# A change to a kernel

A Trainium2 kernel in raw Bass. Each change is traced through the code before it is run; then its result is given, and at the end why.

## The inputs

From the reference program:

~~~python
kernel_name = 'mk_conv_attn_hybrid_d2_conv_nchw128_bec5f7'
~~~

The reference program's inputs, by name, type and shape:

~~~text
x: float32 [32, 128, 32, 32]
L0_conv_weight: float32 [128, 128, 3, 3]
L0_conv_bias: float32 [128]
L1_attn_rx_theta: float32 [8]
L1_attn_ry_theta: float32 [8]
L1_attn_w_comb: float32 [128, 128]
L1_attn_b_comb: float32 [128]
L1_attn_w1: float32 [512, 8]
L1_attn_b1: float32 [512]
L1_attn_w2: float32 [128, 512]
L1_attn_b2: float32 [128]
L1_attn_g1: float32 [128]
L1_attn_beta1: float32 [128]
L1_attn_g2: float32 [128]
L1_attn_beta2: float32 [128]
L1_ffn_router_w: float32 [128, 8]
L1_ffn_router_b: float32 [8]
L1_ffn_expert_w: float32 [8, 128, 128]
L1_ffn_expert_b: float32 [8, 128]
~~~

## The kernel

This version passes the check below. Parts that the changes do not touch are left out, as marked.

~~~python
import math
from contextlib import ExitStack
import numpy as np
import concourse.bass as bass
from concourse import mybir
F32 = mybir.dt.float32
F16 = mybir.dt.float16
BF16 = mybir.dt.bfloat16
I32 = mybir.dt.int32
ALU = mybir.AluOpType
ACT = mybir.ActivationFunctionType
AX = mybir.AxisListType
IMAGES, C, SIDE, TOKENS = 32, 128, 32, 1024
PADDED = SIDE + 2
GROUP_CHANNELS = 4
BLOCKS = TOKENS // 128
HALF = TOKENS // 2
HEADS, D = 16, 8
QUADS = HEADS // 4
FEATURES, HIDDEN, CHUNKS = 8, 512, 4
PARTS = 3
STACK = PARTS * PARTS * FEATURES
EXPERTS, CHOSEN = 8, 2
GROUPS = QUADS * 2 * BLOCKS
PAIRS = 2 * GROUPS
RING = 6
STRIP = 32
SPLIT = 1024.0
SCORE_SCALE = 1.0 / (math.sqrt(D) * SPLIT * SPLIT)
DATA_SCALE = 512.0
WEIGHT_SCALE = 2.0 ** 14
TINY = 1e-30
EXPONENT_BITS = 0x7F800000
PAIR_PRODUCTS = ((0, 0), (0, 1), (1, 0))
ROUND = 1.5 * 2.0 ** 23
TURN_HI = 6.28125
TURN_LO = 2.0 * math.pi - 6.28125
HALF_SINE = (0.7071067781556869, -0.029462767169504807, 0.00036827228376790403,
             -2.1886103953064436e-06, 7.195782692868076e-09)
EPS = 1e-5
FIRST, LAST = -3, IMAGES + 1
OFFSET = {"pre": 3, "conv": 2, "keys": 1, "attend": 0, "finish": -1, "tail": -2}
STEADY_FIRST, STEADY_END, UNROLL, BODIES = 2, IMAGES - 3, 3, 9
# ... lines 44 to 63 left out
JOBS = schedule()
TOGETHER = (1, 3, 5, 7, 9, 17, 19, 25, 27, 29, 32, 34, 50)
IN_PARTS = ("conv", "combine", "project")
CONV_PARTS = ((0, 4, 7, 11, 14, 18, 21, 24, 27), (0, 4, 8, 12, 16, 20, 24, 27))
PROJECT_PARTS = (0, 4, 8, 12, 16)
def is_whole(kind, i, j):
    parts = {"conv": len(CONV_PARTS[i % 2]) - 1, "combine": 2, "project": len(PROJECT_PARTS) - 1}
    return j == parts.get(kind, j + 1) - 1
def banks_in(stages):
    return 1 if "attend" in stages else 4
def numbered(stages):
    out, number = [], 0
    for group, stage, kind, i, j in JOBS:
        if stage in stages:
            out.append((group, stage, kind, i, j, number))
            number += is_whole(kind, i, j)
    return out, number
def stages_of(step):
    if not isinstance(step, int):
        return tuple(OFFSET)
    return tuple(stage for stage, ahead in OFFSET.items() if 0 <= step + ahead < IMAGES)
START = [(-3, ("pre",)), (-2, ("conv",)), (-1, ("keys",)), (-2, ("pre",)), (-1, ("conv",)), (-1, ("pre",))]
SEQUENCE = START + [(step, stages_of(step)) for step in range(LAST + 1)]
def before(step, stages, count):
    if isinstance(step, int):
        return sum(count(of) for _, of in SEQUENCE[:SEQUENCE.index((step, stages))])
    each = count(stages)
    return step * each + (before(STEADY_FIRST, stages, count) - STEADY_FIRST * each)
def conv_hybrid(nc, x, conv_w, conv_b, group_mean, identity, theta, ry, w_comb, b_comb, w1, b1, w2, b2,
                g1, beta1, g2, beta2, router_w, router_b, expert_w, expert_b, earlier, out):
    ctx = ExitStack()
    with ctx:
        def sb(name, shape, dtype=F32):
            return ctx.enter_context(nc.sbuf_tensor(name, shape, dtype))
        def sem(name):
            return ctx.enter_context(nc.semaphore(name))
# ... lines 100 to 149 left out
        key_rows, query_rows = ([nc.dram_tensor(f"{name}_rows{n}", (2 * 128, TOKENS), F16, kind="Internal").ap()
# ... lines 151 to 165 left out
        offset1_bias = sb("offset1_bias", [128, C])
        feature_angle = sb("feature_angle", [128, BLOCKS, FEATURES])
        feature_turns = sb("feature_turns", [128, BLOCKS, FEATURES])
        feature_cos = sb("feature_cos", [128, BLOCKS, FEATURES])
        feature = sb("feature", [128, BLOCKS, FEATURES])
        feature_part = sb("feature_part", [128, PARTS, BLOCKS, FEATURES], BF16)
        feature_stack = sb("feature_stack", [128, BLOCKS, PARTS, PARTS, FEATURES], BF16)
        feature_t = sb("feature_t", [STACK, TOKENS], BF16)
        hidden = sb("hidden", [128, CHUNKS, HALF])
        gated = hidden[:].rearrange("p (n j) t -> p n j t", n=2)
        w_hidden_rest = scratch[0:FEATURES, 0, :].rearrange("p (a f) -> p a f", a=2)
        w_hidden_part = scratch[0:FEATURES, 1:3, :].rearrange("p a f -> p (a f)").bitcast(BF16) \
            [:, 0:PARTS * HIDDEN].rearrange("p (a f) -> p a f", a=PARTS)
        projected = attended
        normed2 = sb("normed2", [128, BLOCKS, C])
        normed3_halves = normed2[:].rearrange("p a c -> p (a c)").bitcast(F16).rearrange("p (v t) -> p v t", v=2)
        x2 = sb("x2", [128, BLOCKS, C])
        normed3, normed3_t = context, context_t
        logits_wide = sb("logits_wide", [128, BLOCKS, STRIP])
# ... lines 185 to 192 left out
        gates_unscaled = sb("gates_unscaled", [128, BLOCKS, EXPERTS])
# ... lines 194 to 198 left out
        mixed = x2
# ... lines 200 to 204 left out
        scores = [ctx.enter_context(nc.psum_tensor(f"scores{n}", [128, 2 * HALF], F32)) for n in range(3)]
        sums_acc = ctx.enter_context(nc.psum_tensor("sums_acc", [128, HALF], F32))
        bank = ctx.enter_context(nc.psum_tensor("bank", [128, HALF], F32))
        def bank_of(stages, number):
            place = number % banks_in(stages)
            return bank[:, :] if place == 0 else scores[(place - 1) // 2][:, (place - 1) % 2 * HALF:((place - 1) % 2 + 1) * HALF]
# ... lines 211 to 216 left out
        job_ready = sem("job_ready")
        job_taken = sem("job_taken")
# ... lines 219 to 230 left out
        normed_ready, normed_biased = sem("normed_ready"), sem("normed_biased")
        angle_ready = sem("angle_ready")
        halves_ready = sem("halves_ready")
        normed1_ready, x1_scaled, x1_bias_ready = sem("normed1_ready"), sem("x1_scaled"), sem("x1_bias_ready")
        normed2_ready, x2_ready = sem("normed2_ready"), sem("x2_ready")
        feature_ready = sem("feature_ready")
        normed3_ready, normed3_split = sem("normed3_ready"), sem("normed3_split")
        below_ready, weight_ready = sem("below_ready"), sem("weight_ready")
        gates_ready, gate_parts_ready = sem("gates_ready"), sem("gate_parts_ready")
        mixed_ready = sem("mixed_ready")
        image_stored = sem("image_stored")
        vector_step = sem("vector_step")
        pool_step = sem("pool_step")
        conv_loads = [(raw_conv, conv_w), (ident[:], identity)]
        expert_loads = [(raw_expert, expert_w)] + \
            [(raw_bias[STRIP * n:STRIP * (n + 1), :], expert_b[0:4 * EXPERTS, 0:4, :].rearrange("r a c -> r (a c)"))
             for n in range(3)]
        loads = [(bias_conv, conv_b.rearrange("c one -> one c").broadcast_to([128, C])),
                 (shift, theta), (ry_angle[:, 0, :], ry), (bias_combine, b_comb),
# ... lines 250 to 254 left out
        FILLS, PREPARED = 8, 3
        MOVES = 4
        def everywhere(row):
            return row[:, :].unsqueeze(1).broadcast_to([128, BLOCKS // 2, row.shape[1]])
        def blocks_of(half):
            return slice(4 * half, 4 * half + 4)
        def job_counter(step, stages):
            jobs, _ = numbered(stages)
            base = before(step, stages, lambda of: numbered(of)[1])
            where = {(kind, i, j): number for _, _, kind, i, j, number in jobs}
            return jobs, base, where
        def wait(engine, semaphore, value):
            if not isinstance(value, int) or value > 0:
                engine.wait_ge(semaphore, value)
        def steps(engine, body):
            first_loop, end_loop = (SEQUENCE.index((step, stages_of(step))) for step in (STEADY_FIRST, STEADY_END))
            for step, stages in SEQUENCE[1:first_loop]:
                body(step, step % UNROLL, stages)
            with engine.Fori(STEADY_FIRST, STEADY_END - BODIES + 1, BODIES) as first:
                for n in range(BODIES):
                    body(first + n, (STEADY_FIRST + n) % UNROLL, tuple(OFFSET))
            for step, stages in SEQUENCE[end_loop:]:
                body(step, step % UNROLL, stages)
        block = ctx.enter_context(nc.Block())
        @block.sync
        def _(sp):
# ... lines 281 to 286 left out
            for pairing in range(PARTS * PARTS):
                sp.dma_start(w_hidden[FEATURES * pairing:FEATURES * (pairing + 1), :],
                             w_hidden_part[:, pairing % PARTS, :]).then_inc(w_hidden_stacked, 16)
            def spill_keys(which):
                for n in range(2):
                    sp.dma_start(key_rows[which].rearrange("(h n s) t -> n h s t", n=2, s=2 * D)[n],
                                 turned[:, which, :]).then_inc(spill_done[which], 16)
                    sp.dma_start(query_rows[which].rearrange("(h n d) t -> n h d t", n=2, d=D)[n],
                                 turned[:, which, :]).then_inc(spill_done[which], 16)
            def move_keys(which):
                for q in range(2):
                    quad = 2 * which + q
                    for tile, rows_of in ((keys, key_rows[which]), (queries, query_rows[which])):
                        sp.dma_start(tile[:, quad, :],
                                     rows_of.rearrange("(n q s) t -> q n s t", q=2, s=STRIP)[q]) \
                            .then_inc(keys_moved[which], 16)
            def step_program(step, phase, stages):
                jobs, base, where = job_counter(step, stages)
                if "tail" in stages:
                    sp.wait_ge(job_taken, base + where["image", 1, 0] + 1)
                    sp.dma_start(out[step + OFFSET["tail"], :, :], image_out[:]).then_inc(image_stored, 16)
                if "attend" in stages:
                    if "tail" not in stages:
                        wait(sp, scores_ready, step * PAIRS)
                    sp.wait_ge(spill_done[1], 16 * MOVES * step + 16 * MOVES)
                    move_keys(1)
                if "conv" in stages and ("pre" in stages or "attend" not in stages):
                    sp.wait_ge(job_taken, base + where["conv", 1, 6] + 1)
                    sp.dma_start(image[:], x[step + OFFSET["pre"], :, :]).then_inc(image_loaded, 16)
                if "keys" in stages:
                    at = step + OFFSET["keys"]
                    sp.wait_ge(job_taken, base + where["key", 0, 0] + 1)
                    spill_keys(0)
                    sp.wait_ge(spill_done[0], 16 * MOVES * at + 16 * MOVES)
                    move_keys(0)
                    sp.wait_ge(job_taken, base + where["key", 1, 0] + 1)
                    spill_keys(1)
# ... lines 324 to 326 left out
        def _(pe):
            pe.wait_ge(conv_loaded, 16 * len(conv_loads))
            pe.wait_ge(filled, FILLS)
            pe.wait_ge(peaks_ready, 1)
            nc.tensor.matmul(bank[0:3, 0:128], peak[:], ident[:], start=True, stop=True).then_inc(peaks_moved, 1)
            pe.wait_ge(peaks_ready, 2)
            nc.tensor.matmul(bank[:, 128:131], ones[:], peak_on_diagonal[:, 0:3], start=True,
                             stop=True).then_inc(peaks_moved, 1)
            pe.wait_ge(weights_split, 1)
            def where_is(group):
                unit = group // 16
                return 2 * (unit // 2) + group // 8 % 2, unit % 2, group % 8
            def score_group(image_at, phase, group):
                quad, half, blk = where_is(group)
                if group % 32 == 0:
                    pe.wait_ge(keys_moved[group // 32], 16 * MOVES * image_at + 16 * MOVES)
                wait(pe, probs_ready, image_at * PAIRS + (2 * group - 1))
                for head in range(4):
                    rows = slice(STRIP * head, STRIP * (head + 1))
# ... lines 346 to 350 left out
                    if head % 2 == 1:
                        last.then_inc(scores_ready, 1)
            def sum_group(image_at, phase, group, scored):
                quad, half, blk = where_is(group)
                unit = group // 16
                if group % 32 == 0:
                    pe.wait_ge(values_ready[group // 32], image_at + 1)
                if group % 16 == 0:
                    wait(pe, sums_saved, image_at * QUADS + unit)
                if not scored:
                    pe.wait_ge(probs_ready, image_at * PAIRS + (2 * group + 2))
                for head in range(4):
                    pair = 2 * phase + 2 * group + head // 2
# ... lines 364 to 367 left out
                if group % 16 == 15:
                    last.then_inc(sums_ready, 1)
            def job(step, stages, base, where, stage, kind, i, j, number):
                at = step + OFFSET[stage]
                to = bank_of(stages, number)
                banks = banks_in(stages)
                def taken(*which):
                    if banks > 1:
                        pe.wait_ge(job_taken, base + where[which] + 1)
                if j == 0 or kind not in IN_PARTS:
                    wait(pe, job_taken, base + max(0, number + 1 - banks))
                if kind == "conv":
                    if j == 0:
                        pe.wait_ge(padded_ready, at + 1)
                    for n in range(CONV_PARTS[i][j], CONV_PARTS[i][j + 1]):
                        tap, (of_weight, of_data) = n // 3, PAIR_PRODUCTS[n % 3]
                        row = i * SIDE // 2 + tap // 3
                        last = nc.tensor.matmul(to[:, :], w_conv[:, of_weight, tap, :],
                                                padded[:, of_data, row:row + SIDE // 2, tap % 3:tap % 3 + SIDE],
                                                start=(n == 0), stop=(n == 26))
                elif kind in ("tokens", "turn_tokens", "image"):
                    if kind == "turn_tokens":
                        pe.wait_ge(normed3_ready, 2 * at + i + 1)
                    elif kind == "tokens":
                        taken("conv", i, len(CONV_PARTS[i]) - 2)
                    else:
                        pe.wait_ge(mixed_ready, BLOCKS * at + 4 * i + 4)
                    source = {"turn_tokens": normed3, "image": mixed}
                    for n in range(4):
                        blk = 4 * i + n
                        piece = layer0[:, 128 * blk:128 * (blk + 1)] if kind == "tokens" else source[kind][:, blk, :]
                        last = nc.tensor.transpose(to[:, 128 * n:128 * (n + 1)], piece, ident[:])
                elif kind == "key":
                    if i == 0:
                        pe.wait_ge(halves_ready, at + 1)
                    for blk in range(BLOCKS):
                        piece = halves[:, HEADS * blk + 8 * i:HEADS * blk + 8 * i + 8, :, :]
                        last = nc.tensor.transpose(to[:, :].bitcast(F16)[:, 128 * blk:128 * (blk + 1)],
                                                   piece.rearrange("p h v d -> p (h v d)"), ident16[:])
                elif kind == "combine":
                    if j == 0:
                        pe.wait_ge(context_turned, 2 * at + i + 1)
                    for n in range(2 * j, 2 * j + 2):
                        last = nc.tensor.matmul(to[:, 128 * n:128 * (n + 1)],
                                                context_t[:, 128 * (4 * i + n):128 * (4 * i + n + 1)],
                                                w_combine[:], start=True, stop=True)
                elif kind == "features":
                    pe.wait_ge(feature_ready, at + 1)
                    for blk in range(BLOCKS):
                        last = nc.tensor.transpose(to[0:STACK, :].bitcast(BF16)[:, 128 * blk:128 * (blk + 1)],
                                                   feature_stack[:, blk, :, :, :].rearrange("p a b f -> p (a b f)"),
                                                   ident_bf16[:])
                elif kind == "turn_gates":
                    pe.wait_ge(gate_parts_ready, at + 1)
                    for half in range(2):
                        last = nc.tensor.transpose(to[0:3 * STRIP, :].bitcast(F16)[:, 128 * half:128 * (half + 1)],
# ... lines 424 to 444 left out
                elif kind == "expert":
                    if i % 4 == 0 and j == 0:
                        pe.wait_ge(normed3_split, 2 * at + (i // 4 + 1))
                    for of_data, of_weight in PAIR_PRODUCTS:
                        last = nc.tensor.matmul(to[:, :], normed3_halves[:, of_data, 128 * i:128 * (i + 1)],
                                                w_expert[:, of_weight, j * HALF:(j + 1) * HALF],
                                                start=(of_data + of_weight == 0), stop=(of_data == 1))
                if is_whole(kind, i, j):
                    last.then_inc(job_ready, 1)
            def step_program(step, phase, stages):
                jobs, base, where = job_counter(step, stages)
                feeds_next = "keys" in stages if "attend" in stages else (step, stages) == START[-1]
                if stages == START[2][1]:
                    pe.wait_ge(weights_loaded, 16 * len(loads))
                    pe.wait_ge(prepared, PREPARED)
                    pe.wait_ge(weights_split, 3)
                    pe.wait_ge(w_hidden_stacked, 16 * PARTS * PARTS)
                def scores_ahead(group):
                    if group + 2 < GROUPS:
                        if "attend" in stages:
                            score_group(step, phase, group + 2)
                        return "attend" in stages
                    if feeds_next:
                        if group + 2 == GROUPS and banks_in(stages) > 1:
                            wait(pe, job_taken, base + numbered(stages)[1])
                        score_group(step + 1, (phase + 1) % UNROLL, group + 2 - GROUPS)
                    return feeds_next
                def sums_of(group, scored):
                    if "attend" in stages:
                        sum_group(step, phase, group, scored)
                def job_behind(group):
                    for at, stage, kind, i, j, number in jobs:
                        if at == group:
                            job(step, stages, base, where, stage, kind, i, j, number)
                for group in range(GROUPS):
                    if group in TOGETHER:
                        sums_of(group, scores_ahead(group))
                        sums_of(group + 1, False)
                        scores_ahead(group + 1)
                        job_behind(group)
                        job_behind(group + 1)
                    elif group - 1 not in TOGETHER:
                        sums_of(group, scores_ahead(group))
                        job_behind(group)
            steps(pe, step_program)
        @block.scalar
        def _(act):
            GATE_GROUP = 42
            for tile, source in loads:
                act.dma_start(tile if isinstance(tile, bass.AP) else tile[:], source).then_inc(weights_loaded, 16)
            def step_program(step, phase, stages):
                for pair in range(PAIRS):
                    if pair == 2 * GATE_GROUP and "finish" in stages:
                        act.wait_ge(below_ready, step + OFFSET["finish"] + 1)
                        nc.scalar.activation(weight[:], below[:], ACT.Exp).then_inc(weight_ready, 1)
                    if "attend" in stages:
                        act.wait_ge(scores_ready, step * PAIRS + (pair + 1))
                        at = 2 * phase + pair
                        nc.scalar.activation(probs[:, at % RING, :], scores[at % 3][:, :], ACT.Exp,
                                             scale=SCORE_SCALE).then_inc(probs_ready, 1)
            steps(act, step_program)
        @block.gpsimd
        def _(pool):
            nc.gpsimd.memset(minus_half[:], -0.5).then_inc(filled, 1)
            nc.gpsimd.memset(eps[:], EPS).then_inc(filled, 1)
            nc.gpsimd.memset(padded[:], 0.0).then_inc(filled, 1)
            nc.gpsimd.memset(w_router[:], 0.0).then_inc(filled, 1)
            nc.gpsimd.memset(extremes[:], 0.0).then_inc(filled, 1)
            nc.gpsimd.memset(ones[:], 1.0).then_inc(filled, 1)
            pool.wait_ge(filled, FILLS)
            done = [0]
            def link(instruction):
                instruction.then_inc(pool_step, 1)
                done[0] += 1
                pool.wait_ge(pool_step, done[0])
            def layer_rstd(layer, at, half):
                blocks = blocks_of(half)
                pool.wait_ge(stats_ready[layer], 2 * at + (half + 1))
                link(nc.gpsimd.tensor_tensor(variance[:, layer, blocks], token_stats[:, layer, blocks, 1],
                                             eps[:, blocks], ALU.add))
                nc.gpsimd.tensor_tensor(rstd[:, layer, blocks], variance[:, layer, blocks], minus_half[:, blocks],
                                        ALU.pow).then_inc(rstd_ready[layer], 1)
            def scale_x1(at, half):
                part = normed1[:, blocks_of(half), :]
                pool.wait_ge(normed1_ready, 2 * at + (half + 1))
                nc.gpsimd.tensor_tensor(part, part, everywhere(gain1), ALU.mult).then_inc(x1_scaled, 1)
                pool.wait_ge(x1_scaled, 2 * at + (half + 1))
                nc.gpsimd.tensor_tensor(x1_bias[:, blocks_of(half), :], part, everywhere(offset1_bias),
                                        ALU.add).then_inc(x1_bias_ready, 1)
            def add_x2(at, phase, half):
                part = normed2[:, blocks_of(half), :]
                pool.wait_ge(normed2_ready, 2 * at + (half + 1))
                link(nc.gpsimd.tensor_tensor(part, part, everywhere(gain2), ALU.mult))
                nc.gpsimd.tensor_tensor(x2[:, blocks_of(half), :], part, tokens[phase][:, blocks_of(half), :],
                                        ALU.add).then_inc(x2_ready, 1)
            def mix(base, where, blk):
                behind = [("expert", blk, 1)] + ([("expert_bias", blk // 4, 0)] if blk < BLOCKS - 1 else [])
                pool.wait_ge(job_taken, base + (max(where[which] for which in behind) + 1))
                pair = gated[:, blk % 2, :, :]
                link(nc.gpsimd.tensor_tensor(pair[:, 0, :], pair[:, 0, :], pair[:, 1, :], ALU.add))
                link(nc.gpsimd.tensor_tensor(pair[:, 0, 0:256], pair[:, 0, 0:256], pair[:, 0, 256:512], ALU.add))
                link(nc.gpsimd.tensor_tensor(pair[:, 0, 0:128], pair[:, 0, 0:128], pair[:, 0, 128:256], ALU.add))
                nc.gpsimd.tensor_tensor(mixed[:, blk, :], mixed[:, blk, :], pair[:, 0, 0:128],
                                        ALU.add).then_inc(mixed_ready, 1)
            def make_angle(at, phase, half):
                blocks = blocks_of(half)
                pool.wait_ge(normed_ready, 2 * at + (half + 1))
                nc.gpsimd.tensor_tensor(angle[:, blocks, :], normed[phase][:, blocks, :], everywhere(shift),
                                        ALU.add).then_inc(angle_ready, 1)
            def bias_residuals(at, phase, half):
                blocks = blocks_of(half)
                pool.wait_ge(angle_ready, 2 * at + (half + 1))
                nc.gpsimd.tensor_tensor(normed[phase][:, blocks, :], normed[phase][:, blocks, :],
                                        everywhere(bias_combine), ALU.add).then_inc(normed_biased, 1)
                link(nc.gpsimd.tensor_tensor(tokens[phase][:, blocks, :], tokens[phase][:, blocks, :],
                                             everywhere(offset2), ALU.add))
            def step_program(step, phase, stages):
                jobs, base, where = job_counter(step, stages)
                done[0] = 0
                finish, keyed, conv, pre = (step + OFFSET[stage] for stage in ("finish", "keys", "conv", "pre"))
                finish_phase, keyed_phase = ((phase + OFFSET[stage]) % UNROLL for stage in ("finish", "keys"))
                if "tail" in stages:
                    mix(base, where, 7)
                if "finish" in stages:
                    scale_x1(finish, 0)
                    layer_rstd(1, finish, 1)
                    scale_x1(finish, 1)
                if "keys" in stages:
                    if "finish" in stages:
                        pool.wait_ge(feature_ready, finish + 1)
                    make_angle(keyed, keyed_phase, 0)
                    make_angle(keyed, keyed_phase, 1)
                    bias_residuals(keyed, keyed_phase, 0)
                    bias_residuals(keyed, keyed_phase, 1)
                if "finish" in stages:
                    layer_rstd(2, finish, 0)
                    add_x2(finish, finish_phase, 0)
                    layer_rstd(2, finish, 1)
                    layer_rstd(3, finish, 0)
                    add_x2(finish, finish_phase, 1)
                    layer_rstd(3, finish, 1)
                if "finish" in stages:
                    mix(base, where, 0)
                if "conv" in stages:
                    layer_rstd(0, conv, 0)
                if "finish" in stages:
                    mix(base, where, 1)
                if "conv" in stages:
                    layer_rstd(0, conv, 1)
                if "finish" in stages:
                    mix(base, where, 2)
                    mix(base, where, 3)
                if "attend" in stages:
                    layer_rstd(1, step, 0)
                if "pre" in stages:
                    pool.wait_ge(group_stats_ready, pre + 1)
                    link(nc.gpsimd.tensor_tensor(group_rstd[:, 0:1], group_stats[:, 1, 0:1], eps[:, 0:1], ALU.add))
                    nc.gpsimd.tensor_tensor(group_rstd[:, 1:2], group_rstd[:, 0:1], minus_half[:, 0:1],
                                            ALU.pow).then_inc(group_rstd_ready, 1)
                if "finish" in stages:
                    for blk in range(4, 7):
                        mix(base, where, blk)
                pool.sem_clear(pool_step)
            step_program(START[0][0], START[0][0] % UNROLL, START[0][1])
            pool.wait_ge(weights_loaded, 16 * len(loads))
            pool.wait_ge(prepared, PREPARED)
            pool.wait_ge(w_hidden_stacked, 16 * PARTS * PARTS)
            steps(pool, step_program)
        @block.vector
        def _(dve):
            done = [0]
            def link(instruction):
                instruction.then_inc(vector_step, 1)
                done[0] += 1
                dve.wait_ge(vector_step, done[0])
            def reduce_angle(w, turn):
                link(nc.vector.tensor_scalar(turn, w, 1.0 / (2.0 * math.pi), ROUND, ALU.mult, ALU.add))
                link(nc.vector.tensor_scalar(turn, turn, ROUND, None, ALU.subtract))
                link(nc.vector.scalar_tensor_tensor(w, turn, -TURN_HI, w, ALU.mult, ALU.add))
                return nc.vector.scalar_tensor_tensor(w, turn, -TURN_LO, w, ALU.mult, ALU.add)
            def half_sine(w, square, to):
                link(nc.vector.tensor_tensor(square, w, w, ALU.mult))
                link(nc.vector.tensor_scalar(to, square, HALF_SINE[-1], None, ALU.mult))
                for coefficient in HALF_SINE[-2:0:-1]:
                    link(nc.vector.scalar_tensor_tensor(to, to, coefficient, square, ALU.add, ALU.mult))
            def from_half_sine(w, square, to):
                link(nc.vector.scalar_tensor_tensor(w, to, HALF_SINE[0], w, ALU.add, ALU.mult))
                link(nc.vector.tensor_tensor(square, w, w, ALU.mult))
                return nc.vector.tensor_scalar(to, square, -1.0, 1.0, ALU.mult, ALU.add)
            def split(whole, parts, rest):
                link(nc.vector.tensor_copy(parts[0], whole))
                link(nc.vector.tensor_tensor(rest, whole, parts[0], ALU.subtract))
                link(nc.vector.tensor_copy(parts[1], rest))
                link(nc.vector.tensor_tensor(rest, rest, parts[1], ALU.subtract))
                return nc.vector.tensor_copy(parts[2], rest)
            def channel_moments(at, part):
                if part == 0:
                    dve.wait_ge(image_loaded, 16 * at + 16)
                    link(nc.vector.bn_stats(pixel_stats[:, 0, :], image[:, 0:HALF]))
                else:
                    link(nc.vector.bn_stats(pixel_stats[:, 1, :], image[:, HALF:TOKENS]))
                    link(nc.vector.bn_aggr(channel_stats[:], pixel_stats[:].rearrange("p a s -> p (a s)")))
# ... lines 647 to 668 left out
            def normalise_image(at, part):
                by_row = layer0[:].rearrange("p (r c) -> p r c", c=SIDE)
                high, low = (padded[:, n, 1:SIDE + 1, 1:SIDE + 1] for n in range(2))
                if part == 0:
                    dve.wait_ge(group_rstd_ready, at + 1)
                    link(nc.vector.tensor_scalar(layer0[:], image[:], group_stats[:, 0, 0:1], group_rstd[:, 1:2],
                                                 ALU.subtract, ALU.mult))
                elif part == 1:
                    link(nc.vector.tensor_scalar(high, by_row, DATA_SCALE, None, ALU.mult))
                else:
                    nc.vector.scalar_tensor_tensor(low, by_row, DATA_SCALE, high, ALU.mult,
                                                   ALU.subtract).then_inc(padded_ready, 1)
            def token_moments(layer, source, blocks, ends_half):
                for blk in blocks:
                    last = nc.vector.bn_stats(block_stats[:, layer, blk, :], source[:, blk, :])
                link(last)
                for blk in blocks:
                    last = nc.vector.bn_aggr(token_stats[:, layer, blk, :], block_stats[:, layer, blk, :])
                if ends_half:
                    last.then_inc(stats_ready[layer], 1)
            def normalise(layer, at, half, source, target, quarters=range(4)):
                dve.wait_ge(rstd_ready[layer], 2 * at + (half + 1))
                for blk in range(4 * half + quarters.start, 4 * half + quarters.stop):
                    last = nc.vector.tensor_scalar(target[:, blk, :], source[:, blk, :], token_stats[:, layer, blk, 0:1],
                                                   rstd[:, layer, blk:blk + 1], ALU.subtract, ALU.mult)
                return last
            def feature_cosines(at):
                dve.wait_ge(x1_scaled, 2 * at + 2)
                link(nc.vector.tensor_tensor(feature_angle[:], normed1[:, :, 0:FEATURES],
                                             offset1[:, 0:FEATURES].unsqueeze(1).broadcast_to([128, BLOCKS, FEATURES]),
                                             ALU.add))
                link(reduce_angle(feature_angle[:], feature_turns[:]))
                half_sine(feature_angle[:], feature_turns[:], feature_cos[:])
                link(from_half_sine(feature_angle[:], feature_turns[:], feature_cos[:]))
            def stack_features():
                link(nc.vector.tensor_tensor(feature[:], feature_cos[:],
                                             ry_angle[:, 2, :].unsqueeze(1).broadcast_to([128, BLOCKS, FEATURES]), ALU.mult))
                link(split(feature[:], [feature_part[:, n, :, :] for n in range(PARTS)], feature_turns[:]))
                for n in range(PARTS):
                    last = nc.vector.tensor_copy(
                        feature_stack[:, :, n, :, :],
                        feature_part[:, n, :, :].unsqueeze(2).broadcast_to([128, BLOCKS, PARTS, FEATURES]))
                last.then_inc(feature_ready, 1)
# ... lines 712 to 734 left out
            def cosine_products(first, end):
                by_head = scratch[:, 2, :].rearrange("p (h d) -> p h d", d=D)
                cos = [by_head[:, :, d] for d in range(D)]
                for d in range(first, end):
                    if d == 1:
                        nc.vector.tensor_tensor(product[:, :, 0], cos[1], cos[2], ALU.mult)
                        link(nc.vector.tensor_tensor(product[:, :, 1], cos[0], cos[1], ALU.mult))
                    else:
                        if d + 1 < D:
                            nc.vector.tensor_tensor(product[:, :, 0], product[:, :, 0], cos[d + 1], ALU.mult)
                        link(nc.vector.tensor_tensor(product[:, :, d], product[:, :, d - 1], cos[d], ALU.mult))
            def split_products(part):
                if part == 0:
                    link(nc.vector.tensor_scalar(halves[:, :, 0, :], product[:], SPLIT, None, ALU.mult))
                else:
                    nc.vector.scalar_tensor_tensor(halves[:, :, 1, :], product[:], SPLIT, halves[:, :, 0, :],
                                                   ALU.mult, ALU.subtract).then_inc(halves_ready, 1)
            def place_values(which, summed, units):
                wait(dve, sums_ready, QUADS * summed + units)
                by_block = product[:].rearrange("p (a h) d -> p a h d", a=BLOCKS)
                for q in range(2):
                    heads = slice(8 * which + q, 8 * which + 8, 2)
                    last = nc.vector.tensor_copy(values[:, :, heads, q * (D + 1):q * (D + 1) + D],
                                                 by_block[:, :, heads, :])
                last.then_inc(values_ready[which], 1)
# ... lines 760 to 778 left out
            def weigh_experts(at):
                dve.wait_ge(weight_ready, at + 1)
                link(nc.vector.scalar_tensor_tensor(chosen[:], rank[:], float(CHOSEN), weight[:], ALU.is_lt, ALU.mult))
                link(nc.vector.tensor_reduce(chosen_sum[:], chosen[:], axis=AX.X, op=ALU.add))
                link(nc.vector.reciprocal(chosen_inv[:], chosen_sum[:]))
                nc.vector.tensor_tensor(gates[:], chosen[:], chosen_inv[:].unsqueeze(2).broadcast_to(gate_shape),
                                        ALU.mult).then_inc(gates_ready, 1)
            def split_gates():
                by_half = gates[:].rearrange("p (h a) e -> p h (a e)", h=2)
                link(nc.vector.tensor_scalar(gate_parts[:, :, 0:3:2, :],
                                             by_half.unsqueeze(2).broadcast_to([128, 2, 2, 4 * EXPERTS]),
                                             DATA_SCALE, None, ALU.mult))
                nc.vector.scalar_tensor_tensor(gate_parts[:, :, 1, :], by_half, DATA_SCALE, gate_parts[:, :, 0, :],
                                               ALU.mult, ALU.subtract).then_inc(gate_parts_ready, 1)
            def unscale_gates(at):
                dve.wait_ge(gates_ready, at + 1)
                link(nc.vector.tensor_scalar(gates_unscaled[:], gates[:], unscale[:, 1:2], None, ALU.mult))
            def split_normed3(half):
                columns = slice(half * HALF, (half + 1) * HALF)
                high, low = (normed3_halves[:, n, columns] for n in range(2))
                link(nc.vector.tensor_scalar(high, normed3_t[:, columns], DATA_SCALE, None, ALU.mult))
                nc.vector.scalar_tensor_tensor(low, normed3_t[:, columns], DATA_SCALE, high, ALU.mult,
                                               ALU.subtract).then_inc(normed3_split, 1)
            def columns_of(half):
                return slice(half * HALF, (half + 1) * HALF)
            def save_sums(at, unit):
                which, half = unit // 2, unit % 2
                dve.wait_ge(sums_ready, QUADS * at + (unit + 1))
                nc.vector.transpose(sums[:, which, columns_of(half)], sums_acc[:, :]).then_inc(sums_saved, 1)
            def divide_sums(at, unit):
                which, half = unit // 2, unit % 2
                dve.wait_ge(sums_saved, QUADS * at + (unit + 1))
                by_square = sums[:, which, columns_of(half)].rearrange("p (b s) -> p b s", s=STRIP)
                inverse = weight_inv[:, unit % 2, :, :]
                link(nc.vector.reciprocal(inverse, by_square[:, :, D:2 * (D + 1):D + 1]))
                link(nc.vector.tensor_tensor(
                    context[:].rearrange("p a c -> p (a c)")[:, columns_of(half)]
                    .rearrange("p (b w q d) -> p w b q d", w=2, q=2, d=D)[:, which],
                    by_square[:, :, 0:2 * (D + 1)].rearrange("p b (q e) -> p b q e", q=2)[:, :, :, 0:D],
                    inverse.unsqueeze(3).broadcast_to([128, 16, 2, D]), ALU.mult))
            def turn_context(half):
                nc.vector.transpose(context_t[:, columns_of(half)],
                                    context[:].rearrange("p a c -> p (a c)")[:, columns_of(half)]).then_inc(context_turned, 1)
            def take(step, phase, stages, base, stage, kind, i, j, number):
# ... lines 823 to 827 left out
                columns = slice(i * HALF, (i + 1) * HALF)
                def taken(instruction):
                    instruction.then_inc(job_taken, 1)
                def before_that(semaphore, value):
                    wait(dve, semaphore, value)
                if kind == "key":
                    before_that(spill_done[i], 16 * MOVES * at)
                elif kind == "image" and i == 0:
                    before_that(image_stored, 16 * at)
                elif kind == "combine" and i == 0:
                    before_that(normed_biased, 2 * at + 2)
                elif kind == "project":
                    before_that(x1_bias_ready, 2 * at + (i + 1))
                elif kind == "expert" and j == 0:
                    before_that(mixed_ready, BLOCKS * at + (i - 1))
                dve.wait_ge(job_ready, base + (number + 1))
                if kind == "conv":
                    taken(nc.vector.scalar_tensor_tensor(layer0[:, columns], frm[:, :], unscale[:, 0:1],
                                                         image[:, columns], ALU.mult, ALU.add))
                elif kind == "tokens":
                    taken(nc.vector.tensor_tensor(tokens[kept][:, blocks, :], by_token, everywhere(bias_conv), ALU.add))
                elif kind == "key":
                    taken(nc.vector.tensor_copy(turned[:, i, :], frm[:, :].bitcast(F16)))
                elif kind == "combine":
# ... lines 852 to 861 left out
                elif kind == "route":
                    taken(nc.vector.transpose(logits_wide[:].rearrange("p a e -> p (a e)"), frm[:, 0:BLOCKS * STRIP]))
                elif kind == "turn_gates":
                    taken(nc.vector.tensor_copy(gates_t[:].rearrange("p h t -> p (h t)"),
                                                frm[0:3 * STRIP, :].bitcast(F16)[:, 0:256]))
                elif kind == "expert_bias":
                    taken(nc.vector.scalar_tensor_tensor(mixed[:, blocks, :], by_token, unscale[:, 2:3], x2[:, blocks, :],
                                                         ALU.mult, ALU.add))
                elif kind == "expert":
                    taken(nc.vector.tensor_tensor(
                        gated[:, i % 2, j, :].rearrange("p (a c) -> p a c", a=4), by_token,
                        gates_unscaled[:, i, 4 * j:4 * j + 4].unsqueeze(2).broadcast_to([128, 4, C]), ALU.mult))
                elif kind == "image":
                    taken(nc.vector.tensor_copy(image_out[:, columns], frm[:, :]))
            def step_program(step, phase, stages):
                jobs, base, where = job_counter(step, stages)
                done[0] = 0
                pre, conv, keyed, finish = (step + OFFSET[stage] for stage in ("pre", "conv", "keys", "finish"))
                kept, keyed_kept = ((phase + OFFSET[stage]) % UNROLL for stage in ("conv", "keys"))
                def made(*which):
                    dve.wait_ge(job_taken, base + (where[which] + 1))
                for group in range(GROUPS):
                    if "attend" in stages:
# ... lines 885 to 902 left out
                    if "finish" in stages:
# ... lines 904 to 921 left out
                        if group in (28, 29):
                            if group == 28:
                                dve.wait_ge(x2_ready, 2 * finish + 1)
                            token_moments(3, x2, range(2 * group - 56, 2 * group - 54), group == 29)
                        if group == 29:
# ... lines 927 to 932 left out
                        if group == 34:
                            dve.wait_ge(x2_ready, 2 * finish + 2)
                            token_moments(3, x2, range(4, 8), True)
                        if group == 36:
# ... lines 937 to 1019 left out
            def split_weight(n, raw, parts):
                link(nc.vector.tensor_scalar(parts[:, 0, :], raw, weight_scale[:, n:n + 1], None, ALU.mult))
                nc.vector.scalar_tensor_tensor(parts[:, 1, :], raw, weight_scale[:, n:n + 1], parts[:, 0, :],
                                               ALU.mult, ALU.subtract).then_inc(weights_split, 1)
# ... lines 1024 to 1046 left out
def kernel(x, L0_conv_weight, L0_conv_bias, L1_attn_rx_theta, L1_attn_ry_theta, L1_attn_w_comb, L1_attn_b_comb,
# ... lines 1048 to 1051 left out
    def rows(row, times=1):
        return np.tile(np.asarray(row)[None, :], (128, times))
    bias_blocks = np.zeros((BLOCKS, EXPERTS, BLOCKS, C), np.float32)
    for blk in range(BLOCKS):
        bias_blocks[blk, :, blk, :] = np.asarray(L1_ffn_expert_b)
    laid_out = {
# ... lines 1058 to 1079 left out
        "earlier": np.tile(np.tril(np.ones((EXPERTS, EXPERTS), np.float32), -1)[None], (128, 1, 1)),
# ... lines 1081 to 1083 left out
    for name, array in laid_out.items():
        array = np.ascontiguousarray(array)
        arrays[f"in_{name}"] = array
        args.append(nc.dram_tensor(f"in_{name}", array.shape, mybir.dt.from_np(array.dtype), kind="ExternalInput").ap())
    out = nc.dram_tensor("out_image", (IMAGES, C, TOKENS), F32, kind="ExternalOutput").ap()
# ... lines 1089 to 1092 left out
~~~

## The check

Each version is built for the chip and then run in the instruction-level simulator with its race detector on. The run must end, and the outputs must be finite and agree with the reference within bounds. A version can fail by a data race, a semaphore race, a deadlock, NaN or inf, wrong values, a read of memory that it has not written, or a refusal by the build. The simulator fills memory that was never written with NaN and refuses most reads of bytes that still belong to an earlier tile.

## Change 1, to the kernel above

~~~diff
--- before.py
+++ after.py
@@ -172,7 +172,6 @@
         feature_stack = sb("feature_stack", [128, BLOCKS, PARTS, PARTS, FEATURES], BF16)
         feature_t = sb("feature_t", [STACK, TOKENS], BF16)
         hidden = sb("hidden", [128, CHUNKS, HALF])
-        gated = hidden[:].rearrange("p (n j) t -> p n j t", n=2)
         w_hidden_rest = scratch[0:FEATURES, 0, :].rearrange("p (a f) -> p a f", a=2)
         w_hidden_part = scratch[0:FEATURES, 1:3, :].rearrange("p a f -> p (a f)").bitcast(BF16) \
             [:, 0:PARTS * HIDDEN].rearrange("p (a f) -> p a f", a=PARTS)
@@ -237,7 +236,6 @@
         normed3_ready, normed3_split = sem("normed3_ready"), sem("normed3_split")
         below_ready, weight_ready = sem("below_ready"), sem("weight_ready")
         gates_ready, gate_parts_ready = sem("gates_ready"), sem("gate_parts_ready")
-        mixed_ready = sem("mixed_ready")
         image_stored = sem("image_stored")
         vector_step = sem("vector_step")
         pool_step = sem("pool_step")
@@ -391,7 +389,7 @@
                     elif kind == "tokens":
                         taken("conv", i, len(CONV_PARTS[i]) - 2)
                     else:
-                        pe.wait_ge(mixed_ready, BLOCKS * at + 4 * i + 4)
+                        taken("expert", 4 * i + 3, 1)
                     source = {"turn_tokens": normed3, "image": mixed}
                     for n in range(4):
                         blk = 4 * i + n
@@ -537,15 +535,6 @@
                 link(nc.gpsimd.tensor_tensor(part, part, everywhere(gain2), ALU.mult))
                 nc.gpsimd.tensor_tensor(x2[:, blocks_of(half), :], part, tokens[phase][:, blocks_of(half), :],
                                         ALU.add).then_inc(x2_ready, 1)
-            def mix(base, where, blk):
-                behind = [("expert", blk, 1)] + ([("expert_bias", blk // 4, 0)] if blk < BLOCKS - 1 else [])
-                pool.wait_ge(job_taken, base + (max(where[which] for which in behind) + 1))
-                pair = gated[:, blk % 2, :, :]
-                link(nc.gpsimd.tensor_tensor(pair[:, 0, :], pair[:, 0, :], pair[:, 1, :], ALU.add))
-                link(nc.gpsimd.tensor_tensor(pair[:, 0, 0:256], pair[:, 0, 0:256], pair[:, 0, 256:512], ALU.add))
-                link(nc.gpsimd.tensor_tensor(pair[:, 0, 0:128], pair[:, 0, 0:128], pair[:, 0, 128:256], ALU.add))
-                nc.gpsimd.tensor_tensor(mixed[:, blk, :], mixed[:, blk, :], pair[:, 0, 0:128],
-                                        ALU.add).then_inc(mixed_ready, 1)
             def make_angle(at, phase, half):
                 blocks = blocks_of(half)
                 pool.wait_ge(normed_ready, 2 * at + (half + 1))
@@ -563,8 +552,6 @@
                 done[0] = 0
                 finish, keyed, conv, pre = (step + OFFSET[stage] for stage in ("finish", "keys", "conv", "pre"))
                 finish_phase, keyed_phase = ((phase + OFFSET[stage]) % UNROLL for stage in ("finish", "keys"))
-                if "tail" in stages:
-                    mix(base, where, 7)
                 if "finish" in stages:
                     scale_x1(finish, 0)
                     layer_rstd(1, finish, 1)
@@ -583,17 +570,9 @@
                     layer_rstd(3, finish, 0)
                     add_x2(finish, finish_phase, 1)
                     layer_rstd(3, finish, 1)
-                if "finish" in stages:
-                    mix(base, where, 0)
                 if "conv" in stages:
                     layer_rstd(0, conv, 0)
-                if "finish" in stages:
-                    mix(base, where, 1)
-                if "conv" in stages:
                     layer_rstd(0, conv, 1)
-                if "finish" in stages:
-                    mix(base, where, 2)
-                    mix(base, where, 3)
                 if "attend" in stages:
                     layer_rstd(1, step, 0)
                 if "pre" in stages:
@@ -601,9 +580,6 @@
                     link(nc.gpsimd.tensor_tensor(group_rstd[:, 0:1], group_stats[:, 1, 0:1], eps[:, 0:1], ALU.add))
                     nc.gpsimd.tensor_tensor(group_rstd[:, 1:2], group_rstd[:, 0:1], minus_half[:, 0:1],
                                             ALU.pow).then_inc(group_rstd_ready, 1)
-                if "finish" in stages:
-                    for blk in range(4, 7):
-                        mix(base, where, blk)
                 pool.sem_clear(pool_step)
             step_program(START[0][0], START[0][0] % UNROLL, START[0][1])
             pool.wait_ge(weights_loaded, 16 * len(loads))
@@ -838,8 +814,6 @@
                     before_that(normed_biased, 2 * at + 2)
                 elif kind == "project":
                     before_that(x1_bias_ready, 2 * at + (i + 1))
-                elif kind == "expert" and j == 0:
-                    before_that(mixed_ready, BLOCKS * at + (i - 1))
                 dve.wait_ge(job_ready, base + (number + 1))
                 if kind == "conv":
                     taken(nc.vector.scalar_tensor_tensor(layer0[:, columns], frm[:, :], unscale[:, 0:1],
@@ -868,9 +842,13 @@
                     taken(nc.vector.scalar_tensor_tensor(mixed[:, blocks, :], by_token, unscale[:, 2:3], x2[:, blocks, :],
                                                          ALU.mult, ALU.add))
                 elif kind == "expert":
-                    taken(nc.vector.tensor_tensor(
-                        gated[:, i % 2, j, :].rearrange("p (a c) -> p a c", a=4), by_token,
-                        gates_unscaled[:, i, 4 * j:4 * j + 4].unsqueeze(2).broadcast_to([128, 4, C]), ALU.mult))
+                    for e in range(4 * j, 4 * j + 4):
+                        last = nc.vector.scalar_tensor_tensor(mixed[:, i, :], by_token[:, e - 4 * j, :],
+                                                              gates_unscaled[:, i, e:e + 1], mixed[:, i, :],
+                                                              ALU.mult, ALU.add)
+                        if e < 4 * j + 3:
+                            link(last)
+                    taken(last)
                 elif kind == "image":
                     taken(nc.vector.tensor_copy(image_out[:, columns], frm[:, :]))
             def step_program(step, phase, stages):
~~~

### Trace

1. The hunks, in order.
 - `gated`, a view of `hidden` (SBUF), is deleted.
 - The semaphore `mixed_ready` is deleted.
 - On the PE, the `image` job waits `taken("expert", 4 * i + 3, 1)` instead of `mixed_ready`.
 - On Pool, `mix` is deleted with its `job_taken` wait, three links and final add.
 - On Pool, the calls for blocks 7, 0, 1, 2, 3 and 4 to 6 go. The two `layer_rstd(0, conv, ...)` calls become neighbours.
 - On DVE, the wait on `mixed_ready` before `expert` with j 0 goes.
 - On DVE, the `expert` take becomes four `scalar_tensor_tensor` into `mixed[:, i, :]`, linked after the first three, with `job_taken` on the fourth.

2. Names. Do `gated`, `mix` and `mixed_ready` survive in any printed line? Every printed use is in the diff and is removed. `hidden` stays. This closes as far as the printed lines go.

3. Operands of the new instruction. `by_token[:, e - 4 * j, :]` is a [128, 128] piece of a PSUM bank, `gates_unscaled[:, i, e:e+1]` is a [128, 1] fp32 pointer scalar in SBUF, and `mixed[:, i, :]` is [128, 128] in SBUF. There is one PSUM tensor input, and the Trainium skill's PSUM page allows at most one to a VectorE instruction. Output and second input coincide element for element. `expert_bias` has the same mixture of operands. For j 1, e runs over 4 to 7, giving PSUM pieces 0 to 3, in bounds. Legal.

4. Arithmetic. Does the sum need `expert_bias` before `expert`? `mixed = x2`, so `expert_bias` computes bias * unscale + x2 in place. It adds to whatever is there, so either order gives x2 + bias + the sum over e of gate times product. The old version added the same eight products in a tree. The new order differs only in rounding, so the values hold if every access is ordered.

5. Who initialises `mixed[:, i, :]`? `add_x2` on Pool writes x2 and raises `x2_ready`. DVE waits `x2_ready` at 2 * finish + 1 (group 28) and + 2 (group 34) before `token_moments(3, ...)`. The `expert` job needs `normed3_split`, which DVE raises from data derived from x2. The bytes are written and visible before the first accumulation.

6. Overwriting x2 for the next image. Could Pool's `add_x2` start while PE still transposes `mixed` for an image? `add_x2` waits `normed2_ready`, raised on the DVE path. The take of an `image` job waits `job_ready`, raised by the last transpose. The exact group of that job is inside `schedule`, left out. The new lines do not move this job, and nothing printed opens a gap.

7. Pool bookkeeping. `done[0]` restarts at 0 each step and `sem_clear(pool_step)` ends it. Every remaining `link` waits for its own count before the clear. In a tail-only step Pool has no links and clears a zero. `layer_rstd(0, conv, 0)` and `(0, conv, 1)` touch different blocks, and each waits its own `stats_ready`. No cycle appears, since Pool now waits for fewer things.

8. PE `image` wait. With banks 1, `taken` emits nothing, but the general wait is `job_taken >= base + number`, so every earlier job is taken, the expert ones included when numbered before. With banks 4, the wait is `base + where["expert", 4i+3, 1] + 1`. For i = 1 the key ("expert", 7, 1) must be in that step. The old `mix(base, where, 7)` under `"tail"` looked up the same key. For i = 0, whether ("expert", 3, 1) shares a step with image 0 rests on `schedule`, which is left out; no fault is claimed.

9. The chain within one job. For j 0, e = 0, 1, 2 each go through `link`, which waits `vector_step` for that instruction. e = 3 reads `mixed[:, i, :]` after e = 2 has completed. Inside one job the order holds. The question moves to the boundary: e = 3 of (i, 0) writes `mixed[:, i, :]` with only `job_taken` attached, and e = 4 of (i, 1) reads it. What does DVE wait on in between?

10. The printed wait is `dve.wait_ge(job_ready, base + (number + 1))`. `job_ready` is raised by PE when job `number` ends. PE started that job after `wait(pe, job_taken, base + max(0, number + 1 - banks))`.
 - Steady steps have "attend", so banks is 1. Let (i, 0) be job 20 and (i, 1) job 21 of a step. PE waits `job_taken >= base + 21`, which includes the increment of (i, 0)'s fourth instruction. `job_ready` then carries that order to DVE. Closed for the loop.
 - First steps: in step 1 (finish image 0) "attend" is also present, banks 1, closed.
 - Step 32: attend would be image 32, absent; finish is image 31, tail is image 30. Stages are ("finish", "tail"), and `banks_in` gives 4. With the same numbers PE waits `job_taken >= base + 18`, three jobs short of covering job 20. The two matmul groups go to different banks, so `job_ready` for 21 can be met while (i, 0)'s fourth instruction is still unfinished.

11. Does another wait close it? The deleted `before_that(mixed_ready, ...)` stood at j 0 only and guarded `gated`, where (i, 0) and (i, 1) wrote different halves and needed no order. The PE `expert` branch waits only `normed3_split`, at i 0 and 4. `taken(last)` raises `job_taken`, and the printed `expert` take waits it nowhere. Links placed between the two takes by the left-out parts of DVE's `step_program` could order the pair, as `link(last)` covers earlier instructions in `token_moments`. Their positions, and `schedule`, are not shown.

12. Is same-engine order enough on DVE? The Trainium skill's VectorE page says the DRAIN does not make a same-engine read-after-write safe, and that a `tensor_copy` of a tile's tail was measured reading stale columns. The kernel agrees: `divide_sums` waits `sums_saved`, raised by DVE itself, and dependent DVE pairs are linked. So (i, 0) to (i, 1) in step 32 is a read and a write of `mixed[:, i, :]` after an unfinished write, with no printed order between them.

13. Other places with the same gap. In step 33, tail only, banks is 4 too. If (7, 0) and (7, 1) are jobs 0 and 1, both PE waits reduce to `base`, and the same pair is open. If `expert_bias` falls within three jobs of an expert of its half, it joins the same chain. The PE read in `image` is covered by step 8's wait.

14. Weighing. Values, operands and Pool's counts come out sound, and steady steps are ordered by the single bank. Step 32, a drain step with four banks, loses the order between the two halves of one block's accumulation. With seven blocks in step 32 and no attend, conv or keys work there, at least one pair without a link between is likely. The forecast is a data race on `mixed`, tempered by the unseen schedule and DVE lines.

Verdict before the run: it fails with a data race (chance of passing: 27 in 100).

### Result

The version failed with a data race.

~~~text
RaceCondition: Single-core race (core 0)
READ(x2) without proper synchronization with prior op WRITE(x2) which is DVE instruction #9258, but this READ is only synchronized with DVE instructions through #9257.
Prior Instruction I-30221 : DVE TensorScalarPtr wait:S[vector_step]>=46 out=[dt.float32@x2_set:[[1024, 128], [1, 128]]] in=[dt.float32@scores0_set+384:[[1024, 128], [1, 128]], dt.float32@gates_unscaled_set+3:[[64, 128], [1, 1]], dt.float32@x2_set:[[1024, 128], [1, 128]]] op0=AluOpType.mult reverse0=False op1=AluOpType.add reverse1=False apply_transpose=False is_tensor_scalar_addr=False is_scalar_tensor_tensor=True is_tensor_tensor_scan=False negate_second_output=False  update:S[job_taken]++1
Current Instruction I-30223 : DVE TensorScalarPtr wait:S[job_ready]>=1357 out=[dt.float32@x2_set:[[1024, 128], [1, 128]]] in=[dt.float32@scores0_set+512:[[1024, 128], [1, 128]], dt.float32@gates_unscaled_set+4:[[64, 128], [1, 1]], dt.float32@x2_set:[[1024, 128], [1, 128]]] op0=AluOpType.mult reverse0=False op1=AluOpType.add reverse1=False apply_transpose=False is_tensor_scalar_addr=False is_scalar_tensor_tensor=True is_tensor_tensor_scan=False negate_second_output=False  update:S[vector_step]++1
~~~

## Trying a fix

Steps 10 to 12 found this: #9258 (I-30221) is expert (0, 0)'s fourth product on x2, and I-30223 is (0, 1)'s first; its `job_ready` 1357 reaches only #9257. The take must wait on `job_taken`; `expert_bias` needs the same, per step 13.

~~~diff
--- before.py
+++ after.py
@@ -815,4 +815,6 @@
                 elif kind == "project":
                     before_that(x1_bias_ready, 2 * at + (i + 1))
+                elif kind in ("expert", "expert_bias"):
+                    before_that(job_taken, base + number)
                 dve.wait_ge(job_ready, base + (number + 1))
                 if kind == "conv":
~~~

`base + number` counts every earlier take, so each product starts after the previous writer of `mixed` has finished, also across steps. DVE alone raises `job_taken` in the printed lines, and takes in number order leave the count reachable; a different order in left-out lines would deadlock. The steady steps already imply this order. The remaining risk is a second fault in the four-bank steps, chiefly the changed `image` wait, which looks sound. Chance of passing: 88 in 100.

The patched version passed the check.

The run confirms the order between the two halves in the simulator; it was not run on a chip. The patch cures the fault but adds more order than needed: a take waits for unrelated earlier takes too. "The take must wait on `job_taken`" is too strong: a `taken("expert", i, 0)` at j 1 in PE's `expert` branch would carry the order where both jobs fall in one step. "`expert_bias` needs the same" guesses at `schedule`; step 13 says "If", and no run tested that half alone. "its `job_ready` 1357 reaches only #9257" names the wrong wait: the order through #9257 comes from the third product's link, the wait for `vector_step` 46 in the message, while `job_ready` here carries only takes from jobs before (0, 0).

## Why change 1 failed

The deciding rule is that a same-engine read-after-write on VectorE needs a wait or an explicit drain; the message reports such a pair without proper synchronization, and the Trainium skill's VectorE page says the DRAIN does not make it safe. Before the change the two takes wrote separate `gated` halves, and Pool's `mix` waited `job_taken` before adding. Harm on a chip is unclear: that page's stale reads were a tile's tail and a [P,1] scalar, whereas this read walks the tile in the writer's order.

The trace in hindsight. The trace's forecast was right. Step 10 decided it, with steps 11 and 12. Jobs 20 and 21 were illustrative; the message shows the second and third places of the bank rotation, and the shortfall of three holds for them too. Step 13's pairs in step 33 and with `expert_bias` rested on the left-out `schedule`; no run reported them, and the patched version's wait covers both kinds. Step 11's doubt is settled for this pair: no left-out link stood between. Step 8's lookup is settled by the passing build, and that run met no fault in step 6's reuse of x2.

To carry over. When separate outputs of two takes become one accumulator on VectorE, check what the later take waits on for the earlier one's last write, in the steps with several banks as well as in the one-bank loop.
